# Pacing the dense chunk sums on TensorE by the arrival of the gathered rows in the early path

A Trainium2 kernel in raw Bass, reviewed for correctness before it was run.

## The reference

~~~python
import numpy as np
import jax
import jax.numpy as jnp
def _softmax(x, axis=-1):
    return jax.nn.softmax(x, axis=axis)
def _gelu(x):
    return jax.nn.gelu(x, approximate=True)
def _silu(x):
    return jax.nn.silu(x)
def _sigmoid(x):
    return jax.nn.sigmoid(x)
def _layernorm(x, axis=-1, eps=1e-05):
    m = jnp.mean(x, axis=axis, keepdims=True)
    v = jnp.var(x, axis=axis, keepdims=True)
    return (x - m) / jnp.sqrt(v + eps)
def _scatter_add(tgt, idx, src, axis=0):
    return tgt.at[idx].add(src)
def _segment_sum(src, seg, n):
    return jax.ops.segment_sum(src, seg, n)
kernel_name = 'mk_gnn_resnorm_d2_gnn_r8_3ee653'
def setup_inputs(seed: int=0):
    np.random.seed(seed)
    _w = jnp.asarray
    def _rec_inputs():
        import jax
        import jax.numpy as jnp
        _gk = jax.random.key(seed)
        x = -0.0005121 + 1.001 * jax.random.normal(jax.random.fold_in(_gk, 1), (6250, 64), jnp.float32)
        src = jax.random.randint(jax.random.fold_in(_gk, 2), (200000,), 0, 6250, jnp.int32)
        dst = jax.random.randint(jax.random.fold_in(_gk, 3), (200000,), 0, 6250, jnp.int32)
        _o = jnp.argsort(dst, stable=True)
        src = src[_o]
        dst = dst[_o]
        edge_type_32 = jax.random.randint(jax.random.fold_in(_gk, 13), (200000,), 0, 32, jnp.int32)
        edge_weight = jax.random.uniform(jax.random.fold_in(_gk, 14), (200000,), jnp.float32, 0.0, 0.999996)
        return (x, src, dst, edge_type_32, edge_weight)
    x, src, dst, edge_type_32, edge_weight = _rec_inputs()
    def _L0_gnn_setup():
        import jax, jax.numpy as jnp
        import numpy as np
        N = 6250
        E = 100000
        IN = 64
        OUT = 64
        R = 32
        B = 4
        key = jax.random.key(seed)
        ks = jax.random.split(key, 8)
        h = jax.random.normal(ks[0], (N, IN), dtype=jnp.float32)
        weight = jax.random.normal(ks[1], (B, IN, OUT), dtype=jnp.float32) * (1.0 / np.sqrt(IN))
        w_comp = jax.random.normal(ks[2], (R, B), dtype=jnp.float32) * (1.0 / np.sqrt(B))
        bias = jax.random.normal(ks[3], (OUT,), dtype=jnp.float32) * 0.02
        src = jax.random.randint(ks[4], (E,), 0, N)
        dst = jax.random.randint(ks[5], (E,), 0, N)
        etype = jax.random.randint(ks[6], (E,), 0, R)
        edge_norm = jax.random.uniform(ks[7], (E,), dtype=jnp.float32)
        return {'h': h, 'weight': weight, 'w_comp': w_comp, 'bias': bias, 'edge_norm': edge_norm, 'src': src, 'dst': dst, 'etype': etype}
    _L0_gnn_all = _L0_gnn_setup()
    _L0_gnn_in = {k: v for k, v in _L0_gnn_all.items() if k in ('weight', 'w_comp', 'bias')}
    del _L0_gnn_all
    def _L1_gnn_setup():
        import jax, jax.numpy as jnp
        import numpy as np
        N_NODES = 12500
        N_EDGES = 400000
        D_IN = 64
        D_OUT = 64
        key = jax.random.key(seed)
        k0, k1, k2, k3 = jax.random.split(key, 4)
        x = jax.random.normal(k0, (N_NODES, D_IN), dtype=jnp.float32)
        edge_index = jax.random.randint(k1, (2, N_EDGES), 0, N_NODES, dtype=jnp.int64)
        edge_weight = jax.random.uniform(k2, (N_EDGES,), dtype=jnp.float32)
        W = jax.random.normal(k3, (D_IN, D_OUT), dtype=jnp.float32) / jnp.sqrt(jnp.float32(D_IN))
        b = jnp.zeros((D_OUT,), dtype=jnp.float32)
        return {'x': x, 'edge_index': edge_index, 'edge_weight': edge_weight, 'W': W, 'b': b}
    _L1_gnn_all = _L1_gnn_setup()
    _L1_gnn_in = {k: v for k, v in _L1_gnn_all.items() if k in ('W', 'b')}
    del _L1_gnn_all
    return {'x': x, 'src': src, 'dst': dst, 'edge_type_32': edge_type_32, 'edge_weight': edge_weight, 'L0_gnn_weight': _L0_gnn_in['weight'], 'L0_gnn_w_comp': _L0_gnn_in['w_comp'], 'L0_gnn_bias': _L0_gnn_in['bias'], 'L1_gnn_W': _L1_gnn_in['W'], 'L1_gnn_b': _L1_gnn_in['b']}
def reference(x, src, dst, edge_type_32, edge_weight, L0_gnn_weight, L0_gnn_w_comp, L0_gnn_bias, L1_gnn_W, L1_gnn_b):
    import jax
    import jax.numpy as jnp
    def _L0_gnn_ref(h, weight, w_comp, bias, edge_norm, src, dst, etype):
        import jax, jax.numpy as jnp
        import numpy as np
        N = 6250
        E = 100000
        IN = 64
        OUT = 64
        R = 32
        B = 4
        coeff = w_comp[etype]
        h_src = h[src]
        msg_b = jnp.einsum('ei,bio->ebo', h_src, weight)
        msg = jnp.einsum('ebo,eb->eo', msg_b, coeff)
        msg = msg * edge_norm[:, None]
        agg = jax.ops.segment_sum(msg, dst, num_segments=N)
        return jax.nn.relu(agg + bias)
    def _L1_gnn_ref(x, edge_index, edge_weight, W, b):
        import jax, jax.numpy as jnp
        import numpy as np
        N_NODES = 12500
        N_EDGES = 400000
        D_IN = 64
        D_OUT = 64
        N = x.shape[0]
        src, dst = (edge_index[0], edge_index[1])
        loop = jnp.arange(N, dtype=src.dtype)
        src = jnp.concatenate([src, loop])
        dst = jnp.concatenate([dst, loop])
        ew = jnp.concatenate([edge_weight.astype(x.dtype), jnp.ones((N,), dtype=x.dtype)])
        deg = jax.ops.segment_sum(ew, dst, num_segments=N)
        deg_inv = jnp.where(deg > 0, 1.0 / deg, 0.0)
        norm = deg_inv[dst] * ew
        h = x @ W
        msg = norm[:, None] * h[src]
        out = jax.ops.segment_sum(msg, dst, num_segments=N)
        return out + b
    edge_index = jnp.stack([src, dst])
    x = _layernorm(x + _L0_gnn_ref(x, L0_gnn_weight, L0_gnn_w_comp, L0_gnn_bias, edge_weight, src, dst, edge_type_32), axis=-1)
    x = _layernorm(x + _L1_gnn_ref(x, edge_index, edge_weight, L1_gnn_W, L1_gnn_b), axis=-1)
    return x
_drawn_inputs = setup_inputs
def setup_inputs(seed=0):
    import zlib
    import numpy as np
    out = dict(_drawn_inputs(seed))
    spreads = {'L1_gnn_b': (0.0, 0.1)}
    factors = {'L0_gnn_bias': 6.124}
    for name, (base, spread) in spreads.items():
        noise = np.random.default_rng([zlib.crc32(name.encode()), seed]).standard_normal(out[name].shape)
        drawn = base * np.exp(spread * noise) if base else spread * noise
        out[name] = jnp.asarray(drawn.astype(out[name].dtype))
    for name, factor in factors.items():
        out[name] = (out[name] * factor).astype(out[name].dtype)
    return out
~~~

## The kernel before

This version passed the check below.

Parts that the change does not touch are left out, as marked.

~~~python
import concourse.bass as bass
from concourse import mybir
from contextlib import ExitStack
N = 6250
E = 200000
D = 64
R = 32
B = 4
P = 128
CH = 8
U = 3
WIN = 44
CHUNKS = -(-E // P)
ITERS = CHUNKS // (CH * U)
TAIL = CHUNKS - ITERS * CH * U
GROUPS = ITERS * U + 1
BLOCKS = -(-CHUNKS // P)
LEFT = CHUNKS - (BLOCKS - 1) * P
TURN = 4
TURNS = -(-BLOCKS // TURN)
STEPS = (ITERS + 1) * U
TILES = -(-N // P)
WB = 107
NPAD = TILES * P + max(WIN, WB)
BATCH_TILES = (7, 7, 7, 7, 7, 6, 4, 4)
BATCHES = len(BATCH_TILES)
BATCH = max(BATCH_TILES)
FIRST_TILE = [sum(BATCH_TILES[:b]) for b in range(BATCHES + 1)]
HALF = B // 2
EXTRA = -(-N // WIN)
DENSE = U * CH
QUAD = 4
QUADS = CH // QUAD
QUARTERS = U * QUADS
DENSE_CHUNKS = ITERS * DENSE
SPREAD = 7
LANE = P // QUAD
LEAST = 91
BLK = TILES * WB
KEYS = TILES * SPREAD
REACH = SPREAD - 1
OWN = SPREAD - 2
OVER = 4
DENSE_OF = [range(s * CH, s * CH + CH) for s in range(U)]
PAIRS = DENSE // 2
NODES_OF = [OWN] * (DENSE - 1) + [SPREAD]
LAST_BANK = (DENSE - 1) % 4
ROUND = 12582912.0
OFF = 3
GATHERED = ITERS - OFF
GSTEPS = GATHERED * U
FIRST_BUILDS = B * OFF
BASIS_OF = (0, 2, 1, 3)
TURNED_AT = (10, 17, 26, 36, 45, 53, 58)
BEHIND = (11, 20, 29, 39, 48, 56, 61)
NORMED_FROM = [(at + 1) * U + 1 for at in TURNED_AT]
KEY_PIECES = [(0, OFF), (OFF, 6), (OFF + 6, 6)] + [(15 + 10 * m, 10) for m in range(5)]
KEYS_AT = (2, 19, 27, 49, 73, 97, 121, 145)
MOST_KEYS = 10
OVERS_AT = 15
PACED_FROM = 2
OPEN = (8, 18, 27, 36, 46, 54, 59)
QUOTA = {1: (1, 1, 1), 2: (1, 1, 1), 3: (2, 1, 2), 4: (3, 2, 2), 5: (3, 3, 3), 6: (6, 6, 6)}
MANY_FROM = TURNED_AT[6] + 2
VISITS_OF_COEFS = 3
AHEAD_FROM = 5
SLOT = BATCH * P
EARLY_SLOTS = (TILES - BATCH_TILES[-1]) * P // SLOT
FREED_BY = [min(b for b in range(BATCHES) if FIRST_TILE[b + 1] * P >= (v + 1) * SLOT) for v in range(EARLY_SLOTS)]
BANKS = 4
NEAR = 4
KEPT = 8
KEPT_FROM = GSTEPS - 5
FIRST_PATTERN = ((1, ""), (1, ""), (1, ""), (2, ""), (1, ""), (1, "before"), (2, ""), (2, ""), (1, "after"))
NEXT_PATTERN = ((2, ""), (1, ""), (2, ""), (1, "after"), (2, ""), (2, ""), (2, ""), (0, "after"))
FIRST_BUILD_AT = 3
LAST_BUILD_AT = GSTEPS - 5
def plan_builds():
    units, applied_before, applied_after, step = {}, {}, {}, FIRST_BUILD_AT
    for k in range(OFF):
        for n, apply in FIRST_PATTERN if k == 0 else NEXT_PATTERN:
            begun = sum(map(len, units.values()))
            units[step] = list(range(begun, begun + n))
            pair = len(applied_before) + len(applied_after)
            if apply == "before":
                applied_before[step] = pair
            elif apply == "after":
                applied_after[step] = pair
            step += 1
    begun = sum(map(len, units.values()))
    assert begun == FIRST_BUILDS * U and len(applied_before) + len(applied_after) == FIRST_BUILDS // 2
    n = LAST_BUILD_AT + 1 - step
    for m in range(n):
        units[step + m] = list(range(begun + m * ITERS * U // n, begun + (m + 1) * ITERS * U // n))
    return units, applied_before, applied_after
BUILDS_AT, APPLIED_BEFORE, APPLIED_AFTER = plan_builds()
FIRST_APPLY_AT = {pair: step for at in (APPLIED_BEFORE, APPLIED_AFTER) for step, pair in at.items()}
BUILT_AT = [next(step for step in BUILDS_AT if (FIRST_BUILDS + b) * U + U - 1 in BUILDS_AT[step]) for b in range(ITERS)]
DONE = [sum(at <= BUILT_AT[b] + 1 for at in NORMED_FROM) for b in range(ITERS)]
FIRST_APPLIED = DONE.count(0)
APPLY_AT = {BUILT_AT[b] + 1: b for b in range(FIRST_APPLIED, ITERS)}
STORE_AT = {BUILT_AT[b]: b for b in range(ITERS)}
TAKE_AT = {step + 1: b for step, b in APPLY_AT.items()}
LOADED_AFTER = 6
# ... lines 105 to 110 left out
def apart(blocks):
    return [blocks[n] for m in range(0, len(blocks), 4) for n in (m + 1, m + 3, m, m + 2) if n < len(blocks)]
LATE = (3, 6, 12, 15, 18, 27)
NORMS_OF_Y = ((0, 1), (2, 3), (4, 5), (6,), (7,))
# ... lines 115 to 117 left out
def plan_visits():
# ... lines 119 to 130 left out
    late, joined = waiting[:LATE[-1]], [b for b, _, _, _ in waiting[LATE[-1]:]]
    assert len(late) == LATE[-1] and all(unit[1:] == (BATCHES - 2, BATCHES - 1, False) for unit in waiting)
    rest = []
    for b in apart(range(BEHIND[-1])) + apart(range(BEHIND[-1], ITERS)):
        first = DONE[b] if b >= OPEN[-1] else BATCHES - 1
        if b in joined:
            rest.append((b, BATCHES - 2, BATCHES, False))
        else:
            rest += [(b, k, k + 1, b >= OPEN[-1] and k == first) for k in range(first, BATCHES)]
    low = [unit for unit in rest if unit[0] < OPEN[-2]]
    of_two = [unit for unit in rest if unit[0] >= OPEN[-2] and unit[2] < BATCHES]
# ... lines 142 to 144 left out
VISITS, LEFT_OVER, REST = plan_visits()
UNITS = [unit for step in range(GSTEPS) for unit in VISITS[step]] + LEFT_OVER + REST
BEGUN = [sum(len(VISITS[m]) for m in range(n)) for n in range(GSTEPS + 1)]
REST_AT = len(UNITS) - len(REST)
LATE_AT = BEGUN[-1]
UNIT_WORDS = [(FIRST_TILE[end] - FIRST_TILE[k] + bool(with_partial)) * WB for _, k, end, with_partial in UNITS]
LATE_SLOT = max(UNIT_WORDS[LATE_AT:])
SLOTS = 27
JOINED = 3
def plan_late_runs():
    runs = []
    for u in range(LATE_AT, len(UNITS)):
        if (u - LATE_AT) % JOINED and UNITS[u - 1][1:3] == UNITS[u][1:3]:
            runs[-1][1] += 1
# ... lines 159 to 161 left out
LATE_RUNS = plan_late_runs()
RUN_OF = {u0 + m: g for g, (u0, n) in enumerate(LATE_RUNS) for m in range(n)}
COMPLETES = [max(n for n, (b, _, _, _) in enumerate(REST) if b < at) for at in BEHIND]
OVER_AT = 35
TAIL_AT = 40
KEPT_AT = {0: (40, 48), 10: (48, 56), 20: (56, 65)}
TRANSFORM_AFTER = [max(n + 1, OVER_AT + 4 * b + 2) for b, n in enumerate(COMPLETES)]
TAKE_AFTER = [n + 1 for n in TRANSFORM_AFTER]
BEGIN_AFTER = [n + 1 for n in TAKE_AFTER[:-1]] + [len(REST) - 1]
NORM_AFTER = [n + 2 for n in TAKE_AFTER[:-2]] + [len(REST) - 4]
EPS = 1e-5
TINY = 1.1754943508222875e-38
assert TAKE_AFTER[-1] <= BEGIN_AFTER[-1] and BEGIN_AFTER[-2] < NORM_AFTER[-1] < BEGIN_AFTER[-1] and NORMS_OF_Y[-2:] == ((BATCHES - 2,), (BATCHES - 1,))
assert 0 < TAIL <= CH and FIRST_TILE[-1] == TILES and GROUPS <= 2 * P
assert len(TURNED_AT) == BATCHES - 1 and sum(n for _, n in KEY_PIECES) == ITERS
assert (B * SPREAD) <= LANE and TAIL <= QUAD and N - 1 + WB <= NPAD
LAST = N - (TILES - 1) * P
def gnn_two_layers(nc, x, src, dst, etype, eweight, w0, w_comp, bias0, w1, bias1, out):
# ... lines 180 to 184 left out
    ALU = mybir.AluOpType
    ACT = mybir.ActivationFunctionType
    AX = mybir.AxisListType
    table = nc.dram_tensor("x1_table", (TILES * P, D), f32, kind="Internal").ap()
    block_table = nc.dram_tensor("block_table", (ITERS * P, BLK), f32, kind="Internal").ap()
    partial_table = nc.dram_tensor("partial_table", (ITERS * P, WB), f32, kind="Internal").ap()
    edge_arrays = (src, dst, etype, eweight)
    SRC, DST, TYPE, WEIGHT = range(4)
    COLUMN = {SRC: 0, DST: 1, WEIGHT: 2}
    ctx = ExitStack()
    with ctx:
        def sb(name, shape, dt=f32):
            return ctx.enter_context(nc.sbuf_tensor(name, shape, dt))
        def pb(name, shape):
            return ctx.enter_context(nc.psum_tensor(name, shape, f32))
        def sem(name):
            return ctx.enter_context(nc.semaphore(name))
# ... lines 202 to 243 left out
        LO_WORDS, NODE_WORDS, KEY_WORDS = 3 * PAIRS * P, PAIRS * KEYS, DENSE_CHUNKS // 2
# ... lines 245 to 316 left out
        slots += [room[:, at:at + LATE_SLOT] for at in range(BLK, 2 * BLK - LATE_SLOT + 1, LATE_SLOT)]
        n_room_slots = len(slots) - EARLY_SLOTS
        slots += [first_room[:, at:at + LATE_SLOT] for at in range(0, (SLOTS - len(slots)) * LATE_SLOT, LATE_SLOT)]
        assert (SLOTS - EARLY_SLOTS - n_room_slots) * LATE_SLOT <= LO_WORDS + NODE_WORDS + 6 * KEY_WORDS
        def tile_of(u, t):
# ... lines 322 to 333 left out
        step_of_unit = [step for step in range(GSTEPS) for _ in VISITS[step]]
        slot_of, used_last, loads_of, loads_until, free_at = [], [], [0] * len(slots), [], {}
        for u, (b, k, end, with_partial) in enumerate(UNITS):
            v = u % slots_of(step_of_unit[u] // U) if u < LATE_AT else (EARLY_SLOTS + u - LATE_AT) % SLOTS
            assert UNIT_WORDS[u] <= (SLOT if v < EARLY_SLOTS else LATE_SLOT)
# ... lines 339 to 349 left out
        TOGETHER = BATCH * max(len(of) for of in NORMS_OF_Y)
# ... lines 351 to 417 left out
        passes_begun = sem("passes_begun")
        rows_gathered = [sem(f"rows_gathered{s}") for s in range(U)]
        types_hot = sem("types_hot")
        coefs_ready = sem("coefs_ready")
# ... lines 422 to 480 left out
        tail_weighed = sem("tail_weighed")
        unit_loaded = [sem(f"unit_loaded{v}") for v in range(len(slots))]
        unit_read = sem("unit_read")
        unit_added = sem("unit_added")
# ... lines 485 to 497 left out
        N_PARAMS = 4 + 2 + 1 + 5 + 2
        WHOLE = 16 * CH
        PER_PASS = [ITERS * WHOLE + (16 * TAIL if s == 0 else 0) for s in range(U)]
        FREE = 2 * U + 1
        FREE_BANKS = 3
        FREE_HOTS = DENSE
        FREE_TYPES = U + 1
        TYPE_LOADS = 4 * 16
        TYPE_TURNS = (ITERS + 1) // 2
        ALL_HOTS = (FIRST_BUILDS + ITERS) * DENSE + FREE_HOTS
        ALL_SUMMED = GSTEPS + U + FREE
        KEY_STEPS = 10
        FIRST_PARTIAL = [next(b // 2 for b in range(FIRST_APPLIED, ITERS) if b % 2 == r) for r in range(2)]
        START_ITERS = [(i0, min(i0 + 512 // DENSE, ITERS)) for i0 in range(0, ITERS, 512 // DENSE)]
        START_BANKS = [dense_ps[0][:, :], node_ps[:, :], parts_ps[:, :], window_ps[:, 400:512]]
# ... lines 513 to 526 left out
        def norm_of(b):
            return next((n, of) for n, of in enumerate(NORMS_OF_Y) if b in of)
        def stats_at(layer, b):
            return norm_of(b)[1].index(b) * BATCH if layer else 0
        def norm_columns(layer, n):
            return slice(0, BATCH * len(NORMS_OF_Y[n]) if layer else BATCH)
        def halves_of(b):
            middle = (BATCH_TILES[b] + 1) // 2
# ... lines 535 to 548 left out
        def load_unit(queue, u):
            b, k, end, with_partial = UNITS[u]
            v = slot_of[u]
            if used_last[u] is not None:
# ... lines 553 to 561 left out
            queue.wait_ge(blocks_stored[b % 2], 16 * (b // 2 + 1) + 16)
            queue.dma_start(slots[v][:, 0:(FIRST_TILE[end] - FIRST_TILE[k]) * WB],
                         block_table[b * P:(b + 1) * P, FIRST_TILE[k] * WB:FIRST_TILE[end] * WB]).then_inc(unit_loaded[v], 16)
            if with_partial:
                queue.wait_ge(partials_stored[b % 2], 16 * (b // 2 + 1))
                queue.dma_start(partial_of(u), partial_table[b * P:(b + 1) * P, :]).then_inc(unit_loaded[v], 16)
        @block.sync
        def _(sp):
# ... lines 570 to 621 left out
            with sp.If(early == 1):
# ... lines 623 to 637 left out
                for u in range(LATE_AT, LATE_AT + SLOTS):
                    load_unit(sp, u)
                for u in range(LATE_AT + SLOTS, len(UNITS)):
                    load_unit(sp, u)
            with sp.If(early == 0):
# ... lines 643 to 658 left out
        def _(pool):
# ... lines 660 to 681 left out
            def gather_group(indexed, step, s, chunks, rows, behind_sums=False):
                pool.wait_ge(indexed, step + 1)
                pool.sem_inc(gathers_begun, 1)
                for j in range(chunks):
# ... lines 686 to 694 left out
                    pool.indirect_dma_start(gathered_rows[:, s, j, 0:D], None, rows,
                                            bass.IndirectOffsetOnAxis(ap=idx[:, s, j:j + 1], axis=0)
                                            ).then_inc(rows_gathered[s], 16)
            for s in range(U):
                gather_group(first_indexed, s, s, CH, x[:, :])
# ... lines 700 to 709 left out
            def reset_counts(kk):
                pool.wait_ge(group_summed, kk * STEPS + FREE)
                pool.sem_inc(gathers_begun, 1)
                pool.inc_swdge_sem(rows_gathered, PER_PASS, mode="sub")
                pool.drain().then_inc(counts_reset, 1)
            def gather_all(layer, k):
# ... lines 716 to 730 left out
            with pool.If(early == 0):
                for s in range(U):
                    pool.wait_ge(rows_gathered[s], WHOLE)
                pool.inc_swdge_sem(rows_gathered, [WHOLE] * U, mode="sub")
                pool.drain().then_inc(counts_reset, 1)
                with pool.Fori(0, passes) as k:
# ... lines 737 to 765 left out
        def _(act):
# ... lines 767 to 807 left out
            take_turned(DST, dests, edges_ready)
            for n, (bank, (i0, i1)) in enumerate(zip(START_BANKS, START_ITERS)):
                act.wait_ge(starts_spread, n + 1 if n < len(START_ITERS) - 1 else n + 2)
                nc.scalar.copy(starts[:, i0:i1, :], bank[:, 0:(i1 - i0) * DENSE].rearrange("p (i j) -> p i j", j=DENSE))
            nc.scalar.copy(tail_starts[:, :], window_ps[:, 508:508 + TAIL]).then_inc(starts_copied, 1)
# ... lines 813 to 882 left out
            with act.If(early == 1):
# ... lines 884 to 933 left out
                clear_upper(BATCHES - 1)
                for part, bank in enumerate((parts_ps, window_ps)):
                    copy_self(BATCHES - 1, part, bank)
                for n, of in enumerate(NORMS_OF_Y[:-2]):
                    take_root(1, n)
                    for b in of:
                        normalise_all(1, b)
                        store_y(b)
                        if b == BATCHES - 4:
                            take_root(1, len(NORMS_OF_Y) - 2)
                normalise_all(1, BATCHES - 2)
                take_root(1, len(NORMS_OF_Y) - 1)
                store_y(BATCHES - 2)
            with act.If(early == 0):
# ... lines 948 to 961 left out
                with act.Fori(0, passes) as k:
# ... lines 963 to 966 left out
                    index_group(group_summed, step0 + ITERS * U, ITERS * U, 0, TAIL, U)
                for n, of in enumerate(NORMS_OF_Y[:-1]):
                    take_root(1, n)
                    for b in of:
                        normalise_all(1, b)
                        store_y(b)
                take_root(1, len(NORMS_OF_Y) - 1)
        @block.tensor
        def _(pe):
# ... lines 976 to 1025 left out
            pe.wait_ge(edges_ready, TURNS)
            for n, (bank, (i0, i1)) in enumerate(zip(START_BANKS, START_ITERS)):
                if n == 1:
                    pe.wait_ge(bases_read, 1)
                if n == len(START_BANKS) - 1:
                    pe.wait_ge(window_keys_ready, 1)
                nc.tensor.matmul(bank[:, 0:(i1 - i0) * DENSE], ident[:, 0:1].to_broadcast([P, P]),
# ... lines 1033 to 1042 left out
            def look_up_coefs(step, s, chunks, count, halves=None):
# ... lines 1044 to 1050 left out
                if 4 * h + n == chunks:
                    last.then_inc(coefs_ready, count)
            def sum_chunk(q, j):
                n = q * DENSE + j
                pe.wait_ge(hots_ready, n + 2)
# ... lines 1056 to 1073 left out
            def sum_parts(step, s, q, use, chunks, count):
                pe.wait_ge(rows_gathered[s], use)
                pe.wait_ge(factors_ready, step + 2)
                pe.wait_ge(part_copied, step + 1)
# ... lines 1078 to 1107 left out
            def sum_group(layer, step, s, q, use, chunks, count):
                pe.wait_ge(rows_gathered[s], use)
                pe.wait_ge(factors_ready, step + 2)
                pe.wait_ge(window_added, slot_is_free(step))
# ... lines 1112 to 1135 left out
                pe.wait_ge(partial_taken, b)
                for t in range(done):
                    side = t % 2 * D
                    last = nc.tensor.matmul(partial_ps[side:side + D, :], x_nodes[:, t, 1:D + 1], blocks_out[:, b % 2, t, :],
                                            start=(t < 2), stop=(t >= done - 2))
                last.then_inc(block_applied, 1)
            def transform(layer, b, bank):
                for t in range(BATCH_TILES[b]):
                    cols = slice((FIRST_TILE[b] + t) * P, (FIRST_TILE[b] + t + 1) * P)
                    if layer == 0:
                        to = bank[:, t * D:(t + 1) * D]
                        for c in range(HALF):
                            last = nc.tensor.matmul(to, acc0[:, c, cols], w0_sb[:, c, :], start=(c == 0), stop=(c == HALF - 1))
                    else:
                        last = nc.tensor.matmul(bank[:, t * (D + 1):(t + 1) * (D + 1)], acc1[0:D + 1, cols], w1_deg[:, :], start=True, stop=True)
                last.then_inc(nodes_out, 1)
            def turn_x1(b, part, bank, first):
                t0, t1 = halves_of(b)[part]
                pe.wait_ge(x1_normed, b + 1)
                for t in range(t0, t1):
                    last = nc.tensor.transpose(bank[0:D, (t - t0) * P:(t - t0 + 1) * P], x_nodes[:, FIRST_TILE[b] + t, first:first + D], ident[:, :])
                last.then_inc(x1_turned, 1)
            def sum_unit_of_block(u, to):
                b, k, end, with_partial = UNITS[u]
                v = slot_of[u]
                pe.wait_ge(unit_loaded[v], loads_until[u])
                if with_partial:
                    nc.tensor.matmul(to, ident[:, :], partial_of(u), start=True, stop=False, skip_group_check=True)
                tiles = FIRST_TILE[end] - FIRST_TILE[k]
                for t in range(tiles):
                    side = t % 2 * D
                    last = nc.tensor.matmul(to[side:side + D, :], x_nodes[:, FIRST_TILE[k] + t, 1:D + 1], tile_of(u, t),
                                            start=(not with_partial and t < 2), stop=(t >= tiles - 2), skip_group_check=True)
                last.then_inc(unit_read, 1)
            def visit_late(u):
                g = RUN_OF[u]
                u0, n = LATE_RUNS[g]
                if u > u0:
                    return
                if g >= BANKS:
                    pe.wait_ge(unit_added, sum(LATE_RUNS[g - BANKS]))
                _, k, end, _ = UNITS[u0]
                to, of_blocks = runs_ps[g % BANKS][:, 0:n, :], room_of_run(u0, n)
                begun = False
                for m in range(n):
                    pe.wait_ge(unit_loaded[slot_of[u + m]], loads_until[u + m])
                    if UNITS[u + m][3]:
                        nc.tensor.matmul(to[:, m, 0:WB], ident[:, :], partial_of(u + m), start=not begun, stop=False, skip_group_check=True)
                        begun = True
                tiles = FIRST_TILE[end] - FIRST_TILE[k]
                for t in range(tiles):
                    side = t % 2 * D
                    last = nc.tensor.matmul(to[side:side + D, :, 0:WB], x_nodes[:, FIRST_TILE[k] + t, 1:D + 1], of_blocks[:, :, t * WB:(t + 1) * WB],
                                            start=(not begun and t < 2), stop=(t >= tiles - 2), skip_group_check=True)
                last.then_inc(unit_read, n)
            def use_coefs(step):
                pe.wait_ge(coefs_weighted, look_up_of(step - 1) + 2)
                if BEGUN[step]:
                    pe.wait_ge(unit_added, BEGUN[step])
                if step - 1 in APPLY_AT:
                    pe.wait_ge(partial_taken, APPLY_AT[step - 1] + 1)
                for applied in (APPLIED_BEFORE, APPLIED_AFTER):
                    if step - 1 in applied:
                        pe.wait_ge(first_added, applied[step - 1] + 1)
            def transform_near(b):
                bank = y_ps[b % 2]
                if b == 0:
                    pe.wait_ge(self_added, 2 * BATCHES)
                    pe.wait_ge(over_added, OVER)
                if b < BATCHES - 1:
                    pe.wait_ge(unit_added, REST_AT + 1 + COMPLETES[b])
                else:
                    pe.wait_ge(unit_added, len(UNITS))
                    pe.wait_ge(tail_added, 1)
                if b >= 2:
                    pe.wait_ge(nodes_read, BATCHES + b - 1)
                for t in range(BATCH_TILES[b]):
                    cols = slice((FIRST_TILE[b] + t) * P, (FIRST_TILE[b] + t + 1) * P)
                    last = nc.tensor.matmul(bank[:, t * (D + 1):(t + 1) * (D + 1)], acc1[:, cols], w1_twice[:, :], start=True, stop=True)
                last.then_inc(nodes_out, 1)
            with pe.If(early == 1):
                def look_up(step):
                    look_up_coefs(look_up_of(step), step % U, CH, 1)
                def sum_rows(step):
                    sum_parts(step, step % U, step % 2, (step // U + 1) * WHOLE, CH, 1)
                def place(step):
                    place_parts(step, step % 2, CH, 1)
                pe.wait_ge(counts_reset, 1)
                pe.wait_ge(starts_copied, 1)
                pe.wait_ge(overs_read, 1)
                pe.wait_ge(no_node_zeroed, 1)
                look_up(0)
                look_up(1)
                for step in range(2, GSTEPS):
                    i, s = divmod(step, U)
                    turns = TURNED_AT.index(i) if i in TURNED_AT else None
                    turned = TURNED_AT.index(i - 1) if i - 1 in TURNED_AT else None
                    taken = turned_before(i - 1)
                    chunks = [(unit // U, j) for unit in BUILDS_AT.get(step, []) for j in DENSE_OF[unit % U]]
                    ahead = 0 if step in APPLIED_BEFORE else 2
                    for q, j in chunks[:ahead]:
                        sum_chunk(q, j)
                    if taken and s == 0:
                        pe.wait_ge(self_added, 2 * taken)
                    if turns is not None and s == 1:
                        pe.wait_ge(nodes_read, turns + 1)
                    if turned is not None and s == 2:
                        pe.wait_ge(self_added, 2 * turned + 1)
                    sum_rows(step - 2)
                    if step in APPLIED_BEFORE:
                        use_coefs(step)
                        apply_first(APPLIED_BEFORE[step])
                    for q, j in chunks[ahead:5]:
                        sum_chunk(q, j)
                    if i >= MANY_FROM:
                        pe.wait_ge(unit_added, BEGUN[step])
                    place(step - 2)
                    for q, j in chunks[5:]:
                        sum_chunk(q, j)
                    use_coefs(step)
                    if step in APPLIED_AFTER:
                        apply_first(APPLIED_AFTER[step])
                    if step in APPLY_AT:
                        apply_block(APPLY_AT[step])
                    for u in range(BEGUN[step], min(BEGUN[step] + VISITS_OF_COEFS, BEGUN[step + 1])):
                        sum_unit_of_block(u, visit_ps[u - BEGUN[step]])
                    if 2 <= step < OFF + 2:
                        for m in range(U):
                            l = look_up_ahead(step - 2, m)
                            look_up_coefs(l, l % U, CH, 1)
                    look_up(step)
                    if i >= MANY_FROM:
                        pe.wait_ge(window_added, step - 1 + FREE)
                    for u in range(BEGUN[step] + VISITS_OF_COEFS, BEGUN[step + 1]):
                        sum_unit_of_block(u, visit_ps[u - BEGUN[step]])
                    if turns is not None and s == 0:
                        pe.wait_ge(window_added, step - 2 + FREE)
                        if turns == 0:
                            pe.wait_ge(first_added, FIRST_BUILDS // 2)
                        transform(0, turns, parts_ps)
                    if turned is not None and s > 0:
                        turn_x1(turned, s - 1, parts_ps, 1)
                use_coefs(GSTEPS)
                look_up_coefs(look_up_of(GSTEPS), 0, TAIL, U)
                sum_rows(GSTEPS - 2)
                place(GSTEPS - 2)
                late = [LATE_AT] + [LATE_AT + n for n in LATE]
                for u in range(late[0], late[1]):
                    visit_late(u)
                sum_rows(GSTEPS - 1)
                for u in range(late[1], late[2]):
                    visit_late(u)
                place(GSTEPS - 1)
                for u in range(late[2], late[3]):
                    visit_late(u)
                sum_parts(GSTEPS, 0, GSTEPS % 2, GATHERED * WHOLE + 16 * TAIL, TAIL, U)
                for u in range(late[3], late[4]):
                    visit_late(u)
                place_parts(GSTEPS, GSTEPS % 2, TAIL, U)
                for u in range(late[4], late[5]):
                    visit_late(u)
                pe.wait_ge(window_added, ALL_SUMMED)
                transform(0, BATCHES - 1, window_ps)
                for u in range(late[5], late[6]):
                    visit_late(u)
                turn_x1(BATCHES - 1, 0, parts_ps, 1)
                turn_x1(BATCHES - 1, 1, window_ps, 1)
                pe.wait_ge(partial_taken, ITERS)
                pe.wait_ge(coefs_weighted, look_up_of(GSTEPS) + 1 + U)
                for u in range(REST_AT, len(UNITS)):
                    visit_late(u)
                    if u - REST_AT == OVER_AT:
                        sum_over()
                    if u - REST_AT == TAIL_AT:
                        sum_tail()
                    if u - REST_AT in TRANSFORM_AFTER:
                        transform_near(TRANSFORM_AFTER.index(u - REST_AT))
                transform_near(BATCHES - 1)
            with pe.If(early == 0):
                pe.wait_ge(starts_copied, 1)
                with pe.Fori(0, passes) as k:
                    pe.wait_ge(counts_reset, k + 1)
                    pe.sem_inc(passes_begun, 1)
                    with pe.Fori(0, ITERS) as i:
                        for s in range(U):
                            look_up_coefs(k * STEPS + i * U + s, s, CH, 1)
                            sum_group(0, k * STEPS + i * U + s, s, s % 2, i * WHOLE + WHOLE, CH, 1)
                    look_up_coefs(k * STEPS + ITERS * U, 0, TAIL, U)
                    sum_group(0, k * STEPS + ITERS * U, 0, 0, ITERS * WHOLE + 16 * TAIL, TAIL, U)
                pe.wait_ge(window_added, passes * STEPS + FREE)
                for b in range(BATCHES):
                    if b:
                        pe.wait_ge(nodes_read, b)
                        pe.wait_ge(self_added, 2 * b)
                    transform(0, b, sums_ps[0])
                    for part in range(2):
                        turn_x1(b, part, sums_ps[1 + part], 0)
                pe.wait_ge(nodes_read, BATCHES)
                pe.wait_ge(self_added, 2 * BATCHES)
                with pe.Fori(0, passes) as k:
                    kk = k + passes
                    pe.wait_ge(counts_reset, kk + 1)
                    pe.sem_inc(passes_begun, 1)
                    with pe.Fori(0, ITERS) as i:
                        for s in range(U):
                            sum_group(1, kk * STEPS + i * U + s, s, s % 2, i * WHOLE + WHOLE, CH, 1)
                    sum_group(1, kk * STEPS + ITERS * U, 0, 0, ITERS * WHOLE + 16 * TAIL, TAIL, U)
                pe.wait_ge(window_added, passes * 2 * STEPS + FREE)
                for b in range(BATCHES):
                    if b:
                        pe.wait_ge(nodes_read, BATCHES + b)
                    transform(1, b, sums_ps[0])
        @block.vector
        def _(dve):
            nc.vector.memset(edge_rows[:, :, BLOCKS - 1, :], 0.0).then_inc(room_zeroed, 1)
            nc.vector.memset(x_nodes[:, TILES - 1, 0:D], 0.0)
            nc.vector.memset(x_nodes[:, :, D:D + 1], 1.0)
            nc.vector.memset(wc_blocks[:, :, :], 0.0).then_inc(params_zeroed, 1)
            dve.wait_ge(params_zeroed, 1)
# ... lines 1355 to 1474 left out
            nc.vector.scalar_tensor_tensor(window_keys[0:TAIL * LANE, 0, whole:GROUPS], window_ps[0:TAIL * LANE, whole:GROUPS],
                                           node_of_row[0:TAIL * LANE, 0:1], first_base[0:TAIL * LANE, whole:GROUPS], ALU.add,
                                           ALU.subtract).then_inc(window_keys_ready, 1)
            for b, at in enumerate(BEHIND):
                last = nc.vector.tensor_reduce(least_behind[:, b:b + 1], first_base[0:1, (at - 1) * U + 1:GROUPS], AX.X, ALU.min)
            last.then_inc(early_step, 1)
# ... lines 1481 to 1546 left out
            def make_keys(piece):
                first, n = KEY_PIECES[piece]
                its = slice(first, first + n)
                of_chunks = edges[:, :, first * DENSE:(first + n) * DENSE].rearrange("p a (i c) -> p a i c", c=DENSE)
                source, local, weight = (of_chunks[:, COLUMN[a], :, :] for a in (SRC, DST, WEIGHT))
                begin = starts[:, its, :]
# ... lines 1553 to 1574 left out
            def make_hots(q, s):
# ... lines 1576 to 1607 left out
                for w in range(3):
                    last = nc.vector.tensor_tensor(lo_hot[:, w, q0:q1, :, :], lo_hot[:, 2, q0:q1, :, :], part_of_weights(w), ALU.mult)
                last.then_inc(hots_ready, len(js))
            def weigh_ahead(k):
                for m in range(U + 1):
# ... lines 1613 to 1744 left out
            def end_norm(layer, b):
# ... lines 1746 to 1754 left out
                step(nc.vector.scalar_tensor_tensor(rstd[:, of], newton, 1.5, rstd[:, of], ALU.add, ALU.mult), 10)
                if b < (len(NORMS_OF_Y) if layer else BATCHES) - 1:
                    step(nc.vector.scalar_tensor_tensor(neg_mean_rstd[:, of], mean[:, of], -1.0, rstd[:, of], ALU.mult, ALU.mult), 11)
                    dve.sem_inc(norm_ready, 1)
# ... lines 1759 to 1809 left out
            with dve.If(early == 1):
# ... lines 1811 to 1834 left out
                def read_nodes(blocks):
# ... lines 1836 to 1838 left out
                    return zip(blocks, nodes)
                def keep_nodes(first, end):
                    kept_nodes.update(read_nodes(range(first, min(end, ITERS))))
                def node_of(b):
                    if b in kept_nodes:
# ... lines 1844 to 1854 left out
                def list_over():
# ... lines 1856 to 1859 left out
                    all_starts = starts[:, :, :].rearrange("p i j -> p (i j)")
                    for m, c in enumerate(chunks):
                        at = bass.ds(c, 1)
                        nc.vector.tensor_scalar(over_weights[:, m:m + 1], dests[:, at], float(OWN), over_ok[:, m:m + 1],
# ... lines 1864 to 1869 left out
                def add_over(u):
                    _, nodes = nc.values_load_multi_w_load_instructions(
                        over_node[0:1, 0:OVER], engines=[mybir.EngineType.DVE], min_val=0, max_val=N + SPREAD,
                        skip_runtime_bounds_check_because="a node of a listed chunk is one of N, and the first chunk's first stands where none is listed")
                    dve.wait_ge(self_added, 2 * BATCHES)
                    dve.wait_ge(upper_cleared, BATCHES)
                    dve.wait_ge(over_summed, 1)
                    dve.wait_ge(unit_added, u)
                    for m, node in enumerate(nodes):
                        if m:
                            dve.wait_ge(over_added, m)
# ... lines 1881 to 1899 left out
                for step in range(GSTEPS):
# ... lines 1901 to 1904 left out
                    if s == 1 and turns is not None:
                        take_x1(turns, parts_ps)
                    ahead = 2 <= step < OFF + 2
                    if not ahead:
                        types(step)
                    if step == U:
# ... lines 1911 to 1913 left out
                    if step:
                        front(step - 1)
                    if ahead:
                        weigh_ahead(step - 2)
                        types(step)
# ... lines 1919 to 1969 left out
                end_norm(0, BATCHES - 1)
                for u in range(late[5] + 4, len(UNITS)):
                    if u - REST_AT in KEPT_AT:
                        keep_nodes(*KEPT_AT[u - REST_AT])
# ... lines 1974 to 2046 left out
_INS = ['x', 'src', 'dst', 'edge_type_32', 'edge_weight', 'L0_gnn_weight', 'L0_gnn_w_comp', 'L0_gnn_bias', 'L1_gnn_W', 'L1_gnn_b']
_FILL = {'src': 0, 'dst': N - 1, 'edge_type_32': 0, 'edge_weight': 0}
def kernel(**inputs):
# ... lines 2050 to 2055 left out
    for name in _INS:
# ... lines 2057 to 2060 left out
        args.append(nc.dram_tensor(f"in_{name}", a.shape, _mybir.dt.from_np(a.dtype), kind="ExternalInput").ap())
    y = nc.dram_tensor("out_y", (N, D), _mybir.dt.float32, kind="ExternalOutput").ap()
# ... lines 2063 to 2066 left out
~~~

## The change

The dense builds' chunk sums, 8 or 16 in a typical step, are spread over the time in which the Pool engine's gathers for the previous step land. Before chunk `n` of a step, TensorE waits until a proportional share of the previous step's eight row gathers has arrived. The matmuls thus follow the gather stream instead of running in one burst, which should keep TensorE busy more evenly. The arithmetic and the order of the sums stay the same.

~~~diff
--- before.py
+++ after.py
@@ -1232,10 +1232,15 @@
                     turned = TURNED_AT.index(i - 1) if i - 1 in TURNED_AT else None
                     taken = turned_before(i - 1)
                     chunks = [(unit // U, j) for unit in BUILDS_AT.get(step, []) for j in DENSE_OF[unit % U]]
                     ahead = 0 if step in APPLIED_BEFORE else 2
-                    for q, j in chunks[:ahead]:
-                        sum_chunk(q, j)
+                    def sum_chunks(first, end):
+                        for n, (q, j) in list(enumerate(chunks))[first:end]:
+                            if step >= FIRST_BUILD_AT + U:
+                                landed = n * CH // len(chunks) + 1
+                                pe.wait_ge(rows_gathered[(step - 1) % U], (step - 1) // U * WHOLE + 16 * landed)
+                            sum_chunk(q, j)
+                    sum_chunks(0, ahead)
                     if taken and s == 0:
                         pe.wait_ge(self_added, 2 * taken)
                     if turns is not None and s == 1:
                         pe.wait_ge(nodes_read, turns + 1)
@@ -1244,15 +1249,13 @@
                     sum_rows(step - 2)
                     if step in APPLIED_BEFORE:
                         use_coefs(step)
                         apply_first(APPLIED_BEFORE[step])
-                    for q, j in chunks[ahead:5]:
-                        sum_chunk(q, j)
+                    sum_chunks(ahead, 5)
                     if i >= MANY_FROM:
                         pe.wait_ge(unit_added, BEGUN[step])
                     place(step - 2)
-                    for q, j in chunks[5:]:
-                        sum_chunk(q, j)
+                    sum_chunks(5, len(chunks))
                     use_coefs(step)
                     if step in APPLIED_AFTER:
                         apply_first(APPLIED_AFTER[step])
                     if step in APPLY_AT:
~~~

## The check

The check is the build for the chip, then a run in the instruction-level simulator with its race detector on. The run must end, and the outputs must be finite and agree with the reference within bounds. The ways it can end:

A. it passes
B. a data race: two accesses to the same memory (SBUF, PSUM or DRAM) that nothing orders, a PSUM bank conflict among them
C. a semaphore race: a wait that different increments can meet, or an increment or clear that is not ordered with a wait and can change what the wait sees
D. deadlock or hang: instructions wait on each other for ever, whether the build finds the cycle, the simulator stops, or the run times out
E. NaN or inf turns up in an output or on the way
F. wrong values: finite, but they differ from the reference by more than the check allows
G. a read of memory that was never written or still holds another tile's data, or an access out of bounds
H. the build refuses the kernel: no space, an operand or instruction that the hardware rules do not allow, or a check of the builder such as low-precision accumulation
I. the chip stops the program with an error

## The review, before the run

The change adds no data movement and no new buffer. Operands, PSUM banks and start/stop flags are untouched. All risk lies in the new `pe.wait_ge(rows_gathered[(step - 1) % U], (step - 1) // U * WHOLE + 16 * landed)`.

**Indices and targets.** `landed = n * CH // len(chunks) + 1`. With 8 chunks it runs 1 to 8; with 16 it runs 1,1,2,2 up to 8,8. It never exceeds `CH`, so the highest wait is `(step - 1) // U * WHOLE + WHOLE`. That is the count `sum_rows(step - 1)` asks for one iteration later. `CHUNKS` is 1563, `ITERS` 65, `TAIL` 3, `GATHERED` 62 and `GSTEPS` 186. The last build is at step 181, so the latest group waited for is 180, which is gathered. Every target is reachable in total count. An empty chunk list issues no wait.

**Slicing.** `sum_chunks(0, ahead)`, `(ahead, 5)` and `(5, len(chunks))` cover the old three ranges exactly, including `ahead == 0`. The order of `sum_chunk`, and so `hots_ready`, is unchanged.

**Deadlock.** Group step-1 reuses the slot of group step-4. That slot was summed by `sum_rows` in iteration step-2, earlier in TensorE's program. Edge indices do not depend on the current chunks. The Pool gather waits for `indexed`, which ScalarE produces. The visible dependencies point backwards, so no cycle appears. What remains open is `behind_sums` and the omitted lines in `gather_group`. If those pace a gather behind chunk sums of the same iteration, the new wait would close a cycle.

**Overrun by a later trip.** Group step+2 uses the same semaphore, but its slot is freed only by `sum_rows(step - 1)`, after these waits. Increments of another trip cannot meet them. The `inc_swdge_sem(..., mode="sub")` clears shown are in the `early == 0` path.

**Which increments meet the wait.** This place deserves the least trust. `gather_group` issues eight `indirect_dma_start` calls, each with `.then_inc(rows_gathered[s], 16)`, and the visible code waits for no completion between them. Previously TensorE waited only for whole groups: for the groups of eight, `(step // U + 1) * WHOLE`, a multiple of 128. At that count all eight have landed and the set of increments is unique.

Take step 31, whose group 30 uses slot 0 with base 10 * 128 = 1280. The new targets are 1296, 1312 and so on up to 1408. At 1296 up to eight DMAs may be in flight, and any one of them, or a mixture of per-engine increments, can satisfy the wait. Only 1408 is unambiguous.

The Trainium skill's DMA page says that DMAs on one queue are not ordered in completion. It also says an intermediate value of a semaphore shared by DMAs in flight does not tell which data landed. Here no data is read on the strength of the partial wait; `sum_rows` still waits for the full group. That protects the values, but not the determinism of the wait, which a semaphore race detector judges separately. The surrounding code consistently avoids this shape: one `unit_loaded[v]` per slot, `blocks_stored[b % 2]` by parity, and whole-group counts on `rows_gathered`. The only escape is a detector that treats completions on one Pool queue as ordered.

**Data races and PSUM.** A later TensorE start only tightens ordering. Bank reuse in `sum_chunk` keeps its own waits. `gathered_rows` is still read only after the full count. Safe.

**Numerics, uninitialised reads, build.** The same matmuls run in the same order on the same operands, and a wait is a legal TensorE instruction. Safe.

Chances: A 25%, B 3%, C 55%, D 13%, E 0.5%, F 1%, G 0.5%, H 1.5%, I 0.5%.

Forecast: C

## The result

The version failed with a semaphore race.

~~~text
SemaphoreRace: PE (I-23801) waits for semaphore $141 rows_gathered2 >= 144, which can be met by Pool (I-1416) (incremented it to 144) and also by Pool (I-1437) (incremented it to 256): on hardware the wait may pass after either.
~~~

## The repair

A later version passed the same check. Against the failing version:

~~~diff
--- before.py
+++ after.py
@@ -1044,18 +1044,23 @@
                 pe.wait_ge(types_hot, step + 1 + FREE_TYPES)
                 pe.wait_ge(coefs_weighted, step + 1)
                 for h in halves or range(-(-chunks // 4)):
                     n = min(4, chunks - 4 * h)
                     for w in range(3):
                         last = nc.tensor.matmul(coefs_ps[:, 4 * h * B:(4 * h + n) * B], type_hot[0:n * R, s, h, :],
                                                 wc_part[w][0:n * R, 0:n, :].rearrange("p c b -> p (c b)"), start=(w == 0), stop=(w == 2))
                 if 4 * h + n == chunks:
                     last.then_inc(coefs_ready, count)
+            def wait_for_gather(step, v):
+                if step >= PACED_FROM * U:
+                    pe.wait_ge(gathers_begun, step + 1)
+                    if v > 1:
+                        pe.wait_ge(gathers_paced, 3 * (step - PACED_FROM * U) + v // 2)
             def sum_chunk(q, j):
                 n = q * DENSE + j
                 pe.wait_ge(hots_ready, n + 2)
                 if j == 0 and q:
                     pe.wait_ge(chunk_copied, n)
                 nodes = REACH if q < FIRST_BUILDS and j < DENSE - 1 else NODES_OF[j]
                 values = nodes * TILES
                 main = dense_ps[j % 4][:, 0:values]
                 seam = dense_ps[(j + 1) % 4][:, 0:TILES]
@@ -1229,21 +1234,19 @@
                 for step in range(2, GSTEPS):
                     i, s = divmod(step, U)
                     turns = TURNED_AT.index(i) if i in TURNED_AT else None
                     turned = TURNED_AT.index(i - 1) if i - 1 in TURNED_AT else None
                     taken = turned_before(i - 1)
                     chunks = [(unit // U, j) for unit in BUILDS_AT.get(step, []) for j in DENSE_OF[unit % U]]
                     ahead = 0 if step in APPLIED_BEFORE else 2
                     def sum_chunks(first, end):
                         for n, (q, j) in list(enumerate(chunks))[first:end]:
-                            if step >= FIRST_BUILD_AT + U:
-                                landed = n * CH // len(chunks) + 1
-                                pe.wait_ge(rows_gathered[(step - 1) % U], (step - 1) // U * WHOLE + 16 * landed)
+                            wait_for_gather(step - 1, n * CH // len(chunks))
                             sum_chunk(q, j)
                     sum_chunks(0, ahead)
                     if taken and s == 0:
                         pe.wait_ge(self_added, 2 * taken)
                     if turns is not None and s == 1:
                         pe.wait_ge(nodes_read, turns + 1)
                     if turned is not None and s == 2:
                         pe.wait_ge(self_added, 2 * turned + 1)
                     sum_rows(step - 2)
~~~

## Which parts matter

Each of these was run through the same check:

- only the part of the repair at lines 1053 to 1053 (from `def sum_chunk(q, j):`) of the failing version: failed with a semaphore race, as before

## Why

**The fault.** The cause is the wait that the change puts before each chunk sum:

`pe.wait_ge(rows_gathered[(step - 1) % U], (step - 1) // U * WHOLE + 16 * landed)`

`WHOLE` is `16 * CH`, which is 128. On `rows_gathered2` a base of 128 needs `(step - 1) % 3 == 2` and `(step - 1) // 3 == 1`, so `step - 1` is 5 and `step` is 6. That is the first step the guard `step >= FIRST_BUILD_AT + U` lets through.

`FIRST_PATTERN` gives step 6 two units, which is 16 chunks. With `landed = n * CH // len(chunks) + 1`, chunks 0 and 1 both get `landed` 1. Their target is 128 + 16 = 144, the number in the message.

Group 5 consists of eight `indirect_dma_start` calls, each with `.then_inc(rows_gathered[s], 16)` on the same semaphore. They carry it from 128 to 256. The printed lines of `gather_group` put no wait for one gather's completion before the next is issued.

The tool names the increment that reached 144, the first of the group, and the one that reached 256, the last. Since nothing in the printed code orders the eight completions, either may be the one that makes the count reach 144. The same reasoning applies to any target inside this group short of its full count. Only `landed` 8 requires all eight.

The waits that were already there, such as `pe.wait_ge(rows_gathered[s], use)` in `sum_parts`, ask for whole groups. The version before the change shows no other waits on `rows_gathered` in the printed lines of this path, and it passed.

**The repair.** The line that removes the fault is the call site. The partial wait goes, and `wait_for_gather(step - 1, n * CH // len(chunks))` takes its place. That function waits on two other semaphores:

- `gathers_begun` rises by one per group through `pool.sem_inc(gathers_begun, 1)`, executed by Pool in program order. A count of `step + 1` therefore means one particular increment.
- `gathers_paced` is awaited at `3 * (step - PACED_FROM * U) + v // 2`. For `v` from 2 to 7 that is one to three counts into the group.

This cures the ambiguity rather than hiding it, because TensorE no longer waits on `rows_gathered` for part of a set of unordered DMA completions. The pacing changes its meaning: by `gathers_begun` it follows the start of a group on Pool, not the landing of rows. No data depends on it, since `sum_rows` keeps its full-count wait.

The definition of `wait_for_gather`, inserted before `sum_chunk`, does nothing while nothing calls it. The run with that part alone failed with a semaphore race as before. The call site alone would call an undefined name (not run). Deleting the wait outright would give back the order of sums and waits of the version that passed (not run separately); the new waits serve the pacing, not the cure.

**Not settled.** The lines that increment `gathers_paced` are left out. The repair adds no such line, so they must already exist, but what each increment signifies is not shown. Nor is it shown whether the left-out lines of `gather_group` throttle later groups in a way that would narrow the race for them.

## On a chip

On a chip the wait could pass after a mixture of increments from several of the eight gathers: the DMA page of the Trainium skill says that gathers issued from GpSimd raise the semaphore once per DMA engine and that an intermediate value does not tell which data landed. In the printed code no data is read on the strength of that wait, and `sum_rows` still waits for the full group, so the expected harm is imprecise pacing rather than wrong values. No chip run is shown.

## The review in hindsight

The review forecast C, and for the right cause. The deciding step was to ask which increments can meet the target rather than only whether the target is reached: "At 1296 up to eight DMAs may be in flight, and any one of them, or a mixture of per-engine increments, can satisfy the wait. Only 1408 is unambiguous." It then kept safe values apart from a determinate wait, which is why it did not let the intact `sum_rows` wait close the suspicion.

One small weakness is that the worked example was step 31. The guard `step >= FIRST_BUILD_AT + U` opens at step 6, and counting from there gives the target 144 on `rows_gathered[2]`, which is the wait the tool names. The 13% left on deadlock rested on left-out lines and was fair.

## What to carry to other kernels

When a wait is added on a semaphore that several DMAs in flight increment, list every increment that could bring it to the target. A target part-way through a group of unordered DMAs can be met by different ones of them, and the check refused such a wait here although no data is read on it. The full count of the group needs all of them, provided no other increments can reach the semaphore before the wait has passed. To follow the progress of a DMA stream without waiting for the whole group, consider a count that one engine increments in its own program order, and keep the full-count wait for the data: a count raised at issue says nothing about what has landed.
